# A change to a kernel

A Trainium2 kernel in raw Bass. Each change is traced through the code before it is run; then its result is given, and at the end why.

## The inputs

From the reference program:

~~~python
kernel_name = 'mk_audio_tower_d2_tok_audfeat768_r4_a696b9'
~~~

The reference program's inputs, by name, type and shape:

~~~text
x: float32 [64, 90, 750]
L0_tok_W: float32 [192, 1440]
L0_tok_b: float32 [192]
L0_attn_qkv_weight: float32 [576, 192]
L0_attn_qkv_bias: float32 [576]
L0_attn_proj_weight: float32 [192, 192]
L0_attn_proj_bias: float32 [192]
L0_ffn_gate_w: float32 [192, 4]
L0_ffn_gate_b: float32 [4]
L0_ffn_gate_center: float32 [4]
L0_ffn_w1: float32 [4, 192, 768]
L0_ffn_b1: float32 [4, 768]
L0_ffn_w2: float32 [4, 768, 192]
L0_ffn_b2: float32 [4, 192]
L1_attn_wq: float32 [192, 192]
L1_attn_bq: float32 [192]
L1_attn_wk: float32 [192, 192]
L1_attn_bk: float32 [192]
L1_attn_wv: float32 [192, 192]
L1_attn_bv: float32 [192]
L1_attn_w1: float32 [96, 12]
L1_attn_b1: float32 [96]
L1_attn_w2: float32 [12, 8]
L1_attn_b2: float32 [12]
L1_attn_w3: float32 [48, 1]
L1_attn_b3: float32 [48]
L1_attn_w4: float32 [12, 4]
L1_attn_b4: float32 [12]
L1_ffn_Wg: float32 [192, 8]
L1_ffn_bg: float32 [8]
L1_ffn_W1: float32 [8, 192, 768]
L1_ffn_b1: float32 [8, 768]
L1_ffn_W2: float32 [8, 768, 192]
L1_ffn_b2: float32 [8, 192]
~~~

## The kernel

This version passes the check below. Parts that the changes do not touch are left out, as marked.

~~~python
from contextlib import ExitStack
import concourse.bass as bass
from concourse import mybir
F32 = mybir.dt.float32
BF16 = mybir.dt.bfloat16
I32 = mybir.dt.int32
U32 = mybir.dt.uint32
ALU = mybir.AluOpType
ACT = mybir.ActivationFunctionType
AX = mybir.AxisListType
B, CH, T_IN = 64, 90, 750
PATCH, N = 16, 46
C = 192
CA, CB = C // 2, C // 2
TOK = B * N
GB = 8
G = B // GB
GT = GB * N
H, HD = 12, 16
PAIRS = H // 2
PB = PAIRS // 2
NN = 2 * N
# ... lines 23 to 33 left out
class Tower:
# ... lines 35 to 48 left out
    def constants(self):
        nc = self.nc
        with ExitStack() as ctx:
            made = self.semaphore(ctx, "const_made")
            block = ctx.enter_context(nc.Block())
            ident, head, pairsel = self.ident, self.head_mask, self.pair_rows
            @block.gpsimd
            def _(pool):
# ... lines 57 to 71 left out
                after(pool.affine_select(out=pairsel[:, :], in_=pairsel[:, :], compare_op=ALU.is_ge, fill=0.0,
                                         base=0, pattern=[[1, NN]], channel_multiplier=-N))
                after(pool.affine_select(out=pairsel[:, :], in_=pairsel[:, :], compare_op=ALU.is_ge, fill=0.0,
                                         base=N - 1, pattern=[[-1, NN]], channel_multiplier=N))
# ... lines 76 to 91 left out
    def embed(self):
        nc, inp, hT = self.nc, self.inp, self.hT
        x_d = inp["x"][:, :, 0:N * PATCH]
        with ExitStack() as ctx:
# ... lines 96 to 100 left out
            xs = [sb(f"x_group{i}", [96, GB, N * PATCH]) for i in range(2)]
# ... lines 102 to 113 left out
            def _(sp):
# ... lines 115 to 118 left out
                for s in range(2):
                    sp.dma_start(xs[s][0:CH, :, :], x_d[s * GB:(s + 1) * GB].rearrange("b c t -> c b t"))\
                      .then_inc(x_in[s], 16)
                with sp.Fori(0, G // 2 - 1) as i:
                    for s in range(2):
                        sp.wait_ge(y_done[s], i + 1)
                        sp.dma_start(xs[s][0:CH, :, :],
                                     x_d[bass.ds((i * 2 + 2 + s) * GB, GB)].rearrange("b c t -> c b t"))\
# ... lines 127 to 133 left out
            def _(pe):
# ... lines 135 to 144 left out
                with pe.Fori(0, G // 2) as i:
                    for s in range(2):
# ... lines 147 to 149 left out
                        for k in range(2):
                            cols, rows = seg(k)
                            for p in range(PATCH):
                                mm = pe.matmul(psY[s][k][0:rows, 0:GT], wT[:, p, cols],
                                               xs[s][:, :, p:N * PATCH:PATCH], start=(p == 0), stop=(p == PATCH - 1))
# ... lines 155 to 181 left out
    def layernorm(self, name):
        nc, hT, xT = self.nc, self.hT, self.xT
        with ExitStack() as ctx:
# ... lines 185 to 219 left out
            def _(dve):
# ... lines 221 to 224 left out
                with dve.Fori(0, G // 2) as i:
# ... lines 226 to 232 left out
                    for s in range(2):
# ... lines 234 to 236 left out
                        for k in range(2):
                            dve.tensor_tensor(xT[k][0:CA, bass.ds((i * 2 + s) * GT, GT)], cen[s][k][0:CA, :],
                                              inv[s][0:CA, :], ALU.mult).then_inc(normed[s], 1)
            @block.gpsimd
            def _(pool):
                for s in range(2):
                    pool.sem_inc(squared[s], 2)
                with pool.Fori(0, G // 2) as i:
                    for s in range(2):
                        pool.wait_ge(centred[s], i * 2 + 4)
                        pool.wait_ge(var[s], i + 1)
                        for k in range(2):
                            pool.tensor_tensor(sq[s][k][0:CA, :], cen[s][k][0:CA, :], cen[s][k][0:CA, :],
                                               ALU.mult).then_inc(squared[s], 1)
# ... lines 251 to 264 left out
    def attention0(self):
# ... lines 266 to 268 left out
        HALF = GB // 2
        with ExitStack() as ctx:
# ... lines 271 to 281 left out
            qT, kT = sb("qT", [96, 2, GT]), sb("kT", [96, 2, GT])
            qm = sb("q_masked", [96, 2, 3, GB, NN])
            v = sb("v", [96, GB, C])
            shifted = [sb(f"shifted{e}", [NN, 2, PAIRS, N]) for e in range(2)]
            top = [sb(f"top{e}", [NN, 2, PAIRS]) for e in range(2)]
            total = [sb(f"total{e}", [NN, 2, PAIRS]) for e in range(2)]
            inv_total = [sb(f"inv_total{e}", [NN, 2, PAIRS]) for e in range(2)]
# ... lines 289 to 297 left out
            kept = [sem(f"ring_kept{s}") for s in range(2)]
            xg_made, q_masked = sem("xg_made"), sem("q_masked")
            soft = [sem(f"soft_step{e}") for e in range(2)]
            raised = [sem(f"raised{e}") for e in range(2)]
            p_made = [sem(f"p_made{e}") for e in range(2)]
            p_turned = [sem(f"p_turned{k}") for k in range(2)]
            pT_made = [sem(f"pT_made{k}") for k in range(2)]
            pT_used = [sem(f"pT_used{k}") for k in range(2)]
            o_half, o_kept = sem("o_half"), sem("o_kept")
            block = ctx.enter_context(nc.Block())
            TURNED = 3
            QJOB, KJOB, VJOB, SJOB, PJOB = 0, 1, 2, 4, 8
            per = JOBS // 2
            slot_free = lambda i, job: i * per + job // 2 + 1
            job_full = lambda i, job: i * per + job // 2 + 1
            job_kept = lambda i, job: i * per + job // 2 + 2
            @block.sync
            def _(sp):
                sp.dma_start(w_nat[:, 0:6, :], inp["L0_attn_qkv_weight"].rearrange("(r e) c -> e r c", e=96)).then_inc(w_in, 16)
                sp.dma_start(w_nat[:, 6:8, :], inp["L0_attn_proj_weight"].rearrange("(r e) c -> e r c", e=96)).then_inc(w_in, 16)
                sp.dma_start(wT[1][96:97, 0:3, :], inp["L0_attn_qkv_bias"].rearrange("(a r c) -> a r c", a=1, r=3)).then_inc(rows_in, 16)
                sp.dma_start(wT[1][96:97, 3, :], inp["L0_attn_proj_bias"].rearrange("(a c) -> a c", a=1)).then_inc(rows_in, 16)
            @block.gpsimd
            def _(pool):
                pool.memset(v[:, :, :], 0.0).then_inc(zeroed, 1)
                for k in range(2):
                    pool.memset(pT[k][:, :, :], 0.0).then_inc(zeroed, 1)
                pool.wait_ge(zeroed, 3)
                pool.memset(oT[96:97, 1, :], 1.0).then_inc(zeroed, 1)
                pool.memset(xg[96:97, 1, :], 1.0).then_inc(zeroed, 1)
                pool.wait_ge(zeroed, 5)
                for s in range(2):
                    pool.sem_inc(kept[s], 1)
                pool.wait_ge(x_scaled, 2)
                with pool.Fori(0, G) as i:
                    for s in range(2):
# ... lines 334 to 347 stand in the diff
                for r in range(ROUNDS):
                    if r >= 2:
                        pe.wait_ge(wT_made, 2 * r - 2)
                    srcs = [w_nat[:, 2 * r + a, CA * k:CA * k + CA] for k in range(2) for a in range(2)]
                    self.turn_blocks(pe, psT[r % 2], srcs, 96).then_inc(w_turned, 1)
                pe.wait_ge(w_scaled, 2)
                pe.wait_ge(x_scaled, 2)
                pe.wait_ge(wT_made, 2 * ROUNDS)
                pe.wait_ge(rows_in, 32)
                pe.wait_ge(zeroed, 5)
                for k in range(2):
                    pe.sem_inc(p_turned[k], TURNED)
                    pe.sem_inc(pT_used[k], 1)
                with pe.Fori(0, G) as i:
                    def project(job, what, blocks):
                        pe.wait_ge(kept[job % 2], slot_free(i, job))
                        for j, m in enumerate(blocks):
                            for k in range(2):
                                r = CA + k
                                rhs = oT[0:r, k, :] if what == 3 else xT[k][0:r, bass.ds(i * GT, GT)]
                                mm = pe.matmul(ring[job % 2][0:CA, j, 0:GT], wT[k][0:r, what, CA * m:CA * m + CA], rhs,
                                               start=(k == 0), stop=(k == 1))
                        mm.then_inc(full[job % 2], 1)
                    project(QJOB, 0, [0, 1])
                    project(KJOB, 1, [0, 1])
                    pe.wait_ge(xg_made, i * 2 + 2)
                    for d in range(2):
                        job = VJOB + d
                        pe.wait_ge(kept[job % 2], slot_free(i, job))
                        for n in range(4):
                            b = 4 * d + n
                            for k in range(2):
                                r = CA + k
                                mm = pe.matmul(ring[job % 2][0:N, n // 2, C * (n % 2):C * (n % 2) + C],
                                               xg[0:r, k, N * b:N * b + N], wT[k][0:r, 2, :],
                                               start=(k == 0), stop=(k == 1))
                        mm.then_inc(full[job % 2], 1)
                    def scores(bb):
                        job = SJOB + bb
                        pe.wait_ge(kept[job % 2], slot_free(i, job))
                        for j in range(2):
                            b = 2 * bb + j
                            for pr in range(PAIRS):
                                mm = pe.matmul(ring[job % 2][0:NN, j, N * pr:N * pr + N], qm[:, pr // 3, pr % 3, b, :],
                                               kT[:, pr // 3, N * b:N * b + N], start=True, stop=True)
                        mm.then_inc(full[job % 2], 1)
                    pe.wait_ge(kept[KJOB % 2], job_kept(i, KJOB))
                    pe.wait_ge(q_masked, i * H + H)
                    for m in range(2):
                        pe.wait_ge(pT_made[m], i * GB + 1)
                    scores(0)
                    scores(1)
                    for b in range(GB):
# ... lines 401 to 404 left out
                        for k in range(2):
                            for r in range(3):
                                mm = pe.transpose(psT[k][0:N, NN * r:NN * r + NN],
# ... lines 408 to 413 left out
                        for k in range(2):
                            pe.wait_ge(pT_made[k], i * GB + b + 2)
# ... lines 416 to 424 left out
            def _(act):
# ... lines 426 to 434 left out
                with act.Fori(0, G) as i:
                    act.wait_ge(full[QJOB % 2], job_full(i, QJOB))
                    act.activation(qT[:, :, :], ring[QJOB % 2][0:CA, :, 0:GT], ACT.Copy, scale=HD ** -0.5)\
                       .then_inc(kept[QJOB % 2], 1)
                    for d in range(2):
                        job = VJOB + d
                        act.wait_ge(full[job % 2], job_full(i, job))
                        act.activation(v[0:N, 4 * d:4 * d + 4, :].rearrange("n (j a) c -> n j (a c)", j=2),
                                       ring[job % 2][0:N, :, 0:2 * C], ACT.Copy).then_inc(kept[job % 2], 1)
                    def raise_(bb):
                        act.wait_ge(kept[(SJOB + bb) % 2], job_kept(i, SJOB + bb))
# ... lines 446 to 449 left out
                    for b in range(GB):
                        for k in range(2):
                            act.wait_ge(p_turned[k], i * GB + b + 1 + TURNED)
                            act.wait_ge(pT_used[k], i * GB + b + 1)
                            act.activation(pT[k][0:N, :, :].rearrange("n r m -> n (r m)"), psT[k][0:N, 0:3 * NN], ACT.Copy)\
# ... lines 455 to 458 left out
            def _(dve):
                for k in range(2):
                    dve.tensor_reduce(gmax[:, k:k + 1], xT[k][0:CA, :], AX.X, ALU.max, apply_absolute_value=True)\
                       .then_inc(maxed, 1)
                for r in range(ROUNDS):
                    dve.wait_ge(w_turned, r + 1)
                    for k in range(2):
                        dve.tensor_copy(wT[k][0:CA, r, :], psT[r % 2][0:CA, C * k:C * k + C]).then_inc(wT_made, 1)
                dve.wait_ge(wT_made, 6)
                for k in range(2):
                    dve.tensor_reduce(wmax[:, k:k + 1], wT[k][0:CA, 0:3, :], AX.XY, ALU.max, apply_absolute_value=True)\
                       .then_inc(maxed, 1)
                dve.wait_ge(logs, 2)
                dve.tensor_scalar(expo[:, :], lnw[:, :], -0.65, None, ALU.mult).then_inc(scale_step, 1)
                dve.wait_ge(scale_step, 1)
                dve.scalar_tensor_tensor(out=expo[:, :], in0=lng[:, :], scalar=0.35, in1=expo[:, :], op0=ALU.mult,
                                         op1=ALU.add).then_inc(scale_step, 1)
                dve.wait_ge(raised2, 1)
                dve.tensor_scalar(pow2[:, :].bitcast(I32), raw[:, :].bitcast(I32), 0x7F800000, None, ALU.bitwise_and)\
                   .then_inc(scale_step, 1)
                dve.wait_ge(scale_step, 3)
                dve.tensor_tensor(above[:, :], raw[:, :], pow2[:, :], ALU.subtract).then_inc(scale_step, 1)
                dve.scalar_tensor_tensor(out=below[:, :], in0=pow2[:, :], scalar=2.0, in1=raw[:, :], op0=ALU.mult,
                                         op1=ALU.subtract).then_inc(scale_step, 1)
                dve.wait_ge(scale_step, 5)
                dve.tensor_tensor(up[:, :], above[:, :], below[:, :], ALU.is_gt).then_inc(scale_step, 1)
                dve.wait_ge(scale_step, 6)
                dve.scalar_tensor_tensor(out=scale[:, :], in0=up[:, :], scalar=1.0, in1=pow2[:, :], op0=ALU.add,
                                         op1=ALU.mult).then_inc(scale_step, 1)
                dve.wait_ge(scale_step, 7)
                dve.reciprocal(inv_scale[:, :], scale[:, :]).then_inc(scale_step, 1)
                for k in range(2):
                    dve.tensor_scalar(wT[k][0:CA, 0:3, :], wT[k][0:CA, 0:3, :], scale[:, k:k + 1], None, ALU.mult)\
                       .then_inc(w_scaled, 1)
                dve.wait_ge(scale_step, 8)
                for k in range(2):
                    dve.tensor_scalar(xT[k][0:CA, :], xT[k][0:CA, :], inv_scale[:, k:k + 1], None, ALU.mult)\
# ... lines 496 to 501 stand in the diff
                        e, job, n = bb % 2, SJOB + bb, (i * 2 + bb // 2) * 3
                        src = ring[job % 2][0:NN, :, 0:PAIRS * N].rearrange("m j (p n) -> m j p n", p=PAIRS)
                        dve.wait_ge(full[job % 2], job_full(i, job))
                        dve.wait_ge(p_turned[1], i * GB + 2 * bb + 1)
                        dve.tensor_reduce(top[e][:, :, :], src, AX.X, ALU.max).then_inc(soft[e], 1)
                        dve.wait_ge(soft[e], n + 1)
                        dve.tensor_tensor(shifted[e][:, :, :, :], src,
                                          top[e][:, :, :].rearrange("m j (p a) -> m j p a", a=1).to_broadcast([NN, 2, PAIRS, N]),
                                          ALU.subtract).then_inc(kept[job % 2], 1)
                    def normalise(bb):
                        e, n = bb % 2, (i * 2 + bb // 2) * 3
                        dve.wait_ge(raised[e], i * 2 + bb // 2 + 1)
                        dve.tensor_reduce(total[e][:, :, :], shifted[e][:, :, :, :], AX.X, ALU.add).then_inc(soft[e], 1)
                        dve.wait_ge(soft[e], n + 2)
                        dve.reciprocal(inv_total[e][:, :, :], total[e][:, :, :]).then_inc(soft[e], 1)
                        dve.wait_ge(soft[e], n + 3)
                        dve.tensor_tensor(shifted[e][:, :, :, :], shifted[e][:, :, :, :],
                                          inv_total[e][:, :, :].rearrange("m j (p a) -> m j p a", a=1).to_broadcast([NN, 2, PAIRS, N]),
                                          ALU.mult).then_inc(p_made[e], 1)
                    def keep_outputs(d):
                        for k in range(2):
                            src = psO[k][0:CA, 0:4 * NN].rearrange("c (b s n) -> c b s n", b=4, s=2)
                            dst = oT[0:CA, k, 4 * N * d:4 * N * d + 4 * N].rearrange("c (b n) -> c b n", b=4)
                            dve.wait_ge(pT_used[k], i * GB + 4 * d + 4 + 1)
                            dve.tensor_scalar(dst, src[:, :, 0, :], self.half_mask[0:CA, 0:1], None, ALU.mult)\
                               .then_inc(o_half, 1)
                            dve.wait_ge(o_half, i * 4 + 2 * d + k + 1)
                            dve.scalar_tensor_tensor(out=dst, in0=src[:, :, 1, :], scalar=self.half_mask[0:CA, 1:2],
                                                     in1=dst, op0=ALU.mult, op1=ALU.add).then_inc(o_kept, 1)
                    shift(0)
                    shift(1)
                    normalise(0)
                    shift(2)
                    normalise(1)
                    shift(3)
                    normalise(2)
# ... lines 538 to 540 left out
                    for m in range(2):
# ... lines 542 to 544 left out
                        dve.tensor_tensor(h_at, h_at, ring[job % 2][0:CA, 0, 0:GT], ALU.add).then_inc(kept[job % 2], 1)
    def attention1(self):
        nc, inp, hT, xT = self.nc, self.inp, self.hT, self.xT
        JOBS = 36
        QJOB, KJOB, VJOB, AJOB = 0, 2, 10, 12
        NC = 22
        W2, B2, W3, B3, W4, B4 = 0, 8, 9, 13, 17, 21
        HB = H // 2
        KR = 96 + HB
        HALF = 4
        with ExitStack() as ctx:
# ... lines 556 to 559 left out
            kmixT = [sb(f"kmixT{k}", [97, O1, C]) for k in range(2)]
            wide = sb("conv_wide", [NN, PAIRS, NC])
            kmix = sb("kmix", [KR, 2, GB, O1, N])
            qm = sb("q_masked", [KR, 2, 3, GB, NN])
            qT, xg = sb("qT", [96, 2, GT]), sb("xg", [97, 2, GT])
            v, aT = sb("v", [96, GB, C]), sb("aT", [96, GB, NN])
            ring = [ps(f"ring{s}", [128, 2, 512]) for s in range(2)]
            psT = [ps(f"turn{h}", [128, 512]) for h in range(2)]
            psO = ps("o", [128, 2, 512])
            self.attention1_weights(wT, kmixT, wide, kmix, qm, qT, xg, v, aT, ring, psT)
            maps = [sb(f"maps{s}", [NN, GB, O1, N]) for s in range(2)]
            mid = [sb(f"mid{s}", [NN, GB, N]) for s in range(2)]
            fine = [sb(f"fine{s}", [NN, O3, GT]) for s in range(2)]
            amap = [sb(f"amap{s}", [NN, GB, N]) for s in range(2)]
            full = [sem(f"ring_full{s}") for s in range(2)]
            kept = [sem(f"ring_kept{s}") for s in range(2)]
            xg_made, q_masked = sem("xg_made"), sem("q_masked")
            mid_step, mid_made = sem("mid_step"), sem("mid_made")
            fine_made = sem("fine_made")
            amap_step, amap_made = sem("amap_step"), sem("amap_made")
            turned = [sem(f"turned{h}") for h in range(2)]
            aT_made = [sem(f"aT_made{h}") for h in range(2)]
            o_done = [sem(f"o_done{h}") for h in range(2)]
            o_half, o_kept = sem("o_half"), sem("o_kept")
            block = ctx.enter_context(nc.Block())
            per = JOBS // 2
            slot_free = lambda i, job: i * per + job // 2 + 1
            job_full = lambda i, job: i * per + job // 2 + 1
            job_kept = lambda i, job: i * per + job // 2 + 2
            const = lambda p, c: wide[:, p, c:c + 1]
            @block.gpsimd
            def _(pool):
                for s in range(2):
                    pool.sem_inc(kept[s], 1)
                with pool.Fori(0, G) as i:
                    for s in range(2):
# ... lines 596 to 609 stand in the diff
                    pe.sem_inc(turned[h], 2)
                    pe.sem_inc(o_done[h], 1)
                with pe.Fori(0, G) as i:
                    x_at = bass.ds(i * GT, GT)
                    for m in range(2):
                        job = QJOB + m
                        pe.wait_ge(kept[job % 2], slot_free(i, job))
                        for k in range(2):
                            r = CA + k
                            mm = pe.matmul(ring[job % 2][0:CA, 0, 0:GT], wT[k][0:r, 0, CA * m:CA * m + CA],
                                           xT[k][0:r, x_at], start=(k == 0), stop=(k == 1))
                        mm.then_inc(full[job % 2], 1)
                    for o in range(O1):
                        job = KJOB + o
                        pe.wait_ge(kept[job % 2], slot_free(i, job))
                        for m in range(2):
                            for k in range(2):
                                r = CA + k
                                mm = pe.matmul(ring[job % 2][0:CA, m, 0:GT], kmixT[k][0:r, o, CA * m:CA * m + CA],
                                               xT[k][0:r, x_at], start=(k == 0), stop=(k == 1))
                        mm.then_inc(full[job % 2], 1)
                    pe.wait_ge(xg_made, i * 2 + 2)
                    for d in range(2):
                        job = VJOB + d
                        pe.wait_ge(kept[job % 2], slot_free(i, job))
                        for n in range(4):
                            b = 4 * d + n
                            for k in range(2):
                                r = CA + k
                                mm = pe.matmul(ring[job % 2][0:N, n // 2, C * (n % 2):C * (n % 2) + C],
                                               xg[0:r, k, N * b:N * b + N], wT[k][0:r, 1, :],
                                               start=(k == 0), stop=(k == 1))
                        mm.then_inc(full[job % 2], 1)
                    def first_maps(p, bb):
                        job = AJOB + 4 * p + bb
                        pe.wait_ge(kept[job % 2], slot_free(i, job))
                        for j in range(2):
                            b = 2 * bb + j
                            mm = pe.matmul(ring[job % 2][0:NN, j, 0:O1 * N], qm[:, p // 3, p % 3, b, :],
                                           kmix[:, p // 3, b, :, :], start=True, stop=True)
                        mm.then_inc(full[job % 2], 1)
                    def turn(p, product_first):
                        for h in range(2):
                            for b in range(4 * h, 4 * h + 4):
                                at = psT[h][0:N, NN * (b % 4):NN * (b % 4) + NN]
# ... lines 655 to 659 left out
                    def turn_waits(p):
                        pe.wait_ge(amap_made, i * PAIRS + p + 1 + 2)
                        for h in range(2):
                            pe.wait_ge(aT_made[h], i * PAIRS + p + 1)
                    def outputs(p):
# ... lines 665 to 667 left out
                        for h in range(2):
                            pe.wait_ge(aT_made[h], i * PAIRS + p + 2)
# ... lines 670 to 673 left out
                    for k in range(2):
                        pe.wait_ge(kept[k], job_kept(i, VJOB + k))
                    pe.wait_ge(q_masked, i * H + H)
                    for p in range(PAIRS):
# ... lines 678 to 687 left out
                    for p in (PAIRS - 2, PAIRS - 1):
# ... lines 689 to 692 left out
            def _(act):
                act.sem_inc(fine_made, 2 * O3)
                with act.Fori(0, G) as i:
                    for m in range(2):
                        job = QJOB + m
                        act.wait_ge(full[job % 2], job_full(i, job))
                        act.activation(qT[:, m, :], ring[job % 2][0:CA, 0, 0:GT], ACT.Copy, scale=C ** -0.5)\
                           .then_inc(kept[job % 2], 1)
                    for o in range(0, O1, 2):
                        job = KJOB + o
                        act.wait_ge(full[job % 2], job_full(i, job))
                        act.activation(kmix[0:CA, :, :, o, :], ring[job % 2][0:CA, :, 0:GT].rearrange("c k (b n) -> c k b n", b=GB),
                                       ACT.Copy).then_inc(kept[job % 2], 1)
                    for d in range(2):
                        job = VJOB + d
                        act.wait_ge(full[job % 2], job_full(i, job))
                        act.activation(v[0:N, 4 * d:4 * d + 4, :].rearrange("n (j a) c -> n j (a c)", j=2),
                                       ring[job % 2][0:N, :, 0:2 * C], ACT.Copy).then_inc(kept[job % 2], 1)
                    def third(p):
                        act.wait_ge(mid_made, i * PAIRS + p + 1 + 2)
                        act.wait_ge(amap_made, i * PAIRS + p + 1)
                        for j in range(O3):
                            act.activation(fine[p % 2][:, j, :], mid[p % 2][:, :, :].rearrange("m b n -> m (b n)"), ACT.Relu,
                                           bias=const(p, B3 + j), scale=const(p, W3 + j)).then_inc(fine_made, 1)
                    for p in range(PAIRS):
                        act.wait_ge(mid_made, i * PAIRS + p + 1)
                        for bb in range(4):
                            job = AJOB + 4 * p + bb
                            act.wait_ge(full[job % 2], job_full(i, job))
                            act.activation(maps[p % 2][:, 2 * bb:2 * bb + 2, :, :].rearrange("m j o n -> m j (o n)"),
                                           ring[job % 2][0:NN, :, 0:O1 * N], ACT.Relu).then_inc(kept[job % 2], 1)
                            if bb == 1 and p >= 1:
                                third(p - 1)
                    third(PAIRS - 1)
            @block.vector
            def _(dve):
                dve.sem_inc(mid_made, 2)
                dve.sem_inc(amap_made, 2)
                dve.sem_inc(o_kept, 2)
# ... lines 732 to 737 stand in the diff
                        dve.tensor_copy(kmix[0:CA, :, :, o, :], ring[job % 2][0:CA, :, 0:GT].rearrange("c k (b n) -> c k b n", b=GB))\
                           .then_inc(kept[job % 2], 1)
                    def second(p):
                        m = maps[p % 2]
                        for s in range(2):
                            dve.wait_ge(kept[s], job_kept(i, AJOB + 4 * p + 2 + s))
                        dve.wait_ge(fine_made, (i * PAIRS + p) * O3 + O3)
                        for o in range(O1):
                            n = (i * PAIRS + p) * (O1 - 1) + o
                            if o == 0:
                                ins = dve.tensor_scalar(mid[p % 2][:, :, :], m[:, :, 0, :], const(p, W2), const(p, B2), ALU.mult, ALU.add)
                            else:
                                dve.wait_ge(mid_step, n)
                                ins = dve.scalar_tensor_tensor(out=mid[p % 2][:, :, :], in0=m[:, :, o, :], scalar=const(p, W2 + o),
                                                               in1=mid[p % 2][:, :, :], op0=ALU.mult, op1=ALU.add)
                            ins.then_inc(mid_step if o < O1 - 1 else mid_made, 1)
                    def fourth(p):
                        f = fine[p % 2]
                        out = amap[p % 2][:, :, :].rearrange("m b n -> m (b n)")
                        dve.wait_ge(fine_made, (i * PAIRS + p) * O3 + O3 + 2 * O3)
                        dve.wait_ge(turned[1], i * PAIRS + p + 1)
                        for j in range(O3):
                            n = (i * PAIRS + p) * (O3 - 1) + j
                            if j == 0:
                                ins = dve.tensor_scalar(out, f[:, 0, :], const(p, W4), const(p, B4), ALU.mult, ALU.add)
                            else:
                                dve.wait_ge(amap_step, n)
                                ins = dve.scalar_tensor_tensor(out=out, in0=f[:, j, :], scalar=const(p, W4 + j), in1=out,
                                                               op0=ALU.mult, op1=ALU.add)
                            ins.then_inc(amap_step if j < O3 - 1 else amap_made, 1)
                    def keep_turned(p):
                        for h in range(2):
                            dve.wait_ge(turned[h], i * PAIRS + p + 1 + 2)
                            dve.wait_ge(o_done[h], i * PAIRS + p + 1)
                            dve.tensor_copy(aT[0:N, 4 * h:4 * h + 4, :].rearrange("n b m -> n (b m)"), psT[h][0:N, 0:4 * NN])\
                               .then_inc(aT_made[h], 1)
                    def keep_outputs(k):
                        for h in range(2):
                            src = psO[0:CA, h, 0:4 * NN].rearrange("c (b s n) -> c b s n", b=4, s=2)
                            dst = hT[k][0:CA, bass.ds(i * GT + h * (GT // 2), GT // 2)].rearrange("c (b n) -> c b n", b=4)
                            dve.wait_ge(o_done[h], i * PAIRS + 3 * k + 3 + 1)
                            dve.scalar_tensor_tensor(out=dst, in0=src[:, :, 0, :], scalar=self.half_mask[0:CA, 0:1], in1=dst,
                                                     op0=ALU.mult, op1=ALU.add).then_inc(o_half, 1)
                            dve.wait_ge(o_half, i * 4 + 2 * k + h + 1)
                            dve.scalar_tensor_tensor(out=dst, in0=src[:, :, 1, :], scalar=self.half_mask[0:CA, 1:2], in1=dst,
                                                     op0=ALU.mult, op1=ALU.add).then_inc(o_kept, 1)
                    for p in range(PAIRS):
                        if p == PAIRS - 1:
# ... lines 786 to 791 left out
                    keep_turned(PAIRS - 2)
                    fourth(PAIRS - 1)
                    keep_turned(PAIRS - 1)
                    keep_outputs(1)
    def attention1_weights(self, wT, kmixT, wide, kmix, qm, qT, xg, v, aT, ring, psT):
        nc, inp = self.nc, self.inp
        HB, KR = H // 2, 96 + H // 2
        NC = wide.shape[2]
        with ExitStack() as ctx:
# ... lines 801 to 806 left out
            conv = sb("conv", [2, PAIRS, NC])
            small = sb("small", [HB, 3, 96])
# ... lines 809 to 839 left out
            def _(pe):
# ... lines 841 to 846 left out
                pe.transpose(bank[0:HB, 0, 0:96], self.head_mask[0:96, 0:HB], self.ident[0:96, 0:96])
                for k in range(2):
                    mm = pe.transpose(bank[0:HB, 0, 96 + 96 * k:192 + 96 * k], w1_nat[:, HB * k:HB * k + HB], self.ident[0:96, 0:96])
# ... lines 850 to 855 left out
                pe.matmul(ring[1][0:NN, 0, 0:PAIRS * NC], self.pair_rows[:, :], conv[:, :, :], start=True, stop=True)\
# ... lines 857 to 869 left out
            def _(dve):
# ... lines 871 to 876 left out
                dve.tensor_copy(small[:, :, :].rearrange("h a e -> h (a e)"), ring[0][0:HB, 0, 0:288]).then_inc(small_made, 1)
# ... lines 878 to 880 left out
                dve.tensor_copy(wide[:, :, :].rearrange("m p c -> m (p c)"), ring[1][0:NN, 0, 0:PAIRS * NC]).then_inc(wide_made, 1)
                dve.wait_ge(spread_made, 1)
                dve.wait_ge(diag_made, 1)
                for k in range(2):
                    for o in range(O1):
                        ins = dve.tensor_tensor(mixer[:, k, o, :, :], spread[:, k, :, o:o + 1].to_broadcast([96, H, HD]),
                                                diag[:, :].rearrange("p (a d) -> p a d", a=1).to_broadcast([96, H, HD]), ALU.mult)
                        ins.then_inc(mixer_made, 1)
                dve.wait_ge(b1_in, 16)
                for k in range(2):
                    for b in range(GB):
                        dve.tensor_copy(kmix[96:KR, k, b, :, :],
                                        b1_rows[96:KR, k, :].rearrange("h (o n) -> h o n", n=1).to_broadcast([HB, O1, N])).then_inc(rows_made, 1)
                    for h in range(HB):
                        dve.tensor_copy(qm[96:KR, k, h // 2, :, :].rearrange("c b (s n) -> c b s n", s=2)[:, :, h % 2, :],
                                        self.ident[96:KR, 96 + h:97 + h].rearrange("c (b n) -> c b n", b=1).to_broadcast([HB, GB, N]))\
# ... lines 897 to 923 left out
    def route(self, name, E, TOPK, tiles, gate_w, gate_b, centre, pos, weight, expert_of, h_rows, sorted_x, loads):
# ... lines 925 to 927 left out
        S = len(sources)
        with ExitStack() as ctx:
# ... lines 930 to 954 left out
            psP, psC = ps("before", [128, 512]), ps("counts", [128, 512])
# ... lines 956 to 966 left out
            def _(sp):
# ... lines 968 to 972 left out
                sp.dma_start(sorted_x.rearrange("(t p) c -> p t c", p=128),
                             self.zeros[:, :].rearrange("p (t c) -> p t c", t=1).to_broadcast([128, tiles, C])).then_inc(cleared, 16)
# ... lines 975 to 1054 left out
            def _(dve):
# ... lines 1056 to 1061 left out
                over_e = lambda m: m[:, :].rearrange("p (j a) -> p j a", a=1).to_broadcast([128, RT, E])
                over_j = lambda m: m[:, :].rearrange("p (a e) -> p a e", a=1).to_broadcast([128, RT, E])
# ... lines 1064 to 1085 left out
                for t in range(TOPK):
                    step(dve.tensor_reduce(best[t][:, :], score[:, :, :], AX.X, ALU.max))
                    step(dve.tensor_tensor(work[:, :, :], score[:, :, :], over_e(best[t]), ALU.is_equal))
                    step(dve.tensor_tensor(work[:, :, :], work[:, :, :], over_j(e_code), ALU.mult))
                    step(dve.tensor_reduce(code[:, :], work[:, :, :], AX.X, ALU.min))
                    step(dve.tensor_tensor(pick[t][:, :, :], over_e(code), over_j(e_code), ALU.is_equal))
                    step(dve.tensor_tensor(pick[t][:, :, :], pick[t][:, :, :],
                                           self.row_valid[:, :, :].rearrange("p g (q a) -> p (g q) a", a=1).to_broadcast([128, RT, E]),
                                           ALU.mult))
                    if t < TOPK - 1:
                        step(dve.scalar_tensor_tensor(out=score[:, :, :], in0=pick[t][:, :, :], scalar=-3.0e38,
                                                      in1=score[:, :, :], op0=ALU.mult, op1=ALU.add))
                if TOPK == 2:
# ... lines 1099 to 1103 left out
                    step(dve.tensor_tensor(weight[1][:, :], weight[1][:, :], weight[0][:, :], ALU.mult))
# ... lines 1105 to 1129 left out
                step(dve.tensor_scalar(starts[:, :], starts[:, :], 128.0, None, ALU.mult))
# ... lines 1131 to 1133 left out
                for t in range(TOPK):
                    step(dve.tensor_tensor(work[:, :, :], row_of[:, :, :], pick[t][:, :, :], ALU.mult))
# ... lines 1136 to 1139 left out
                step(dve.tensor_tensor(passed[:, :, :], t_index[:, :].rearrange("p (t a) -> p t a", a=1).to_broadcast(in_t),
                                       end[:, :].rearrange("p (a e) -> p a e", a=1).to_broadcast(in_t), ALU.is_ge))
                step(dve.tensor_reduce(count_of[:, :], passed[:, :, :], AX.X, ALU.add))
                step(dve.tensor_scalar(expert_of[:, :], count_of[:, :], float(E - 1), None, ALU.min))
    def run_experts(self, name, E, tiles, func, w1, w2, b2, expert_of, weights_in, sorted_x, sorted_y):
        nc = self.nc
        BODY = (tiles - 2) // 2
        with ExitStack() as ctx:
# ... lines 1148 to 1199 left out
            def _(pe):
                def turn_x(n, s):
                    pe.wait_ge(x_in[s], n * 16 + 16)
                    for k in range(2):
                        mm = pe.transpose(psX[0:CA, s, 128 * k:128 * k + 128], x_in_buf[s][:, CA * k:CA * k + CA], self.ident[:, :])
                    mm.then_inc(x_turned[s], 1)
                def expert(n, s):
                    return pe.value_load(expert_of[0:1, bass.ds(n * 2 + s, 1)], min_val=0, max_val=E - 1)
                def first_product(n, s):
                    e = expert(n, s)
                    pe.wait_ge(x_kept[s], n + 1)
                    for half in range(2):
                        for k in range(2):
                            r = CA + k
                            mm = pe.matmul(psH[s][:, half, 0:F // 2], xt[s][0:r, k, :],
                                           w1[k][0:r, :, :].rearrange("c e f -> c (e f)")[:, bass.ds(e * F + half * (F // 2), F // 2)],
                                           start=(k == 0), stop=(k == 1))
                    mm.then_inc(h_done[s], 1)
                def turn_hidden(n, s):
                    pe.wait_ge(h_kept[s], n + 1)
                    for q in range(FC):
                        mm = pe.transpose(psT[:, q // 3, 128 * (q % 3):128 * (q % 3) + 128], hid[s][:, 128 * q:128 * q + 128],
                                          self.ident[:, :])
                    mm.then_inc(t_done[s], 1)
                def second_product(n, s):
                    e = expert(n, s)
                    pe.wait_ge(y_kept[1 - s], n + 1 + s)
                    pe.wait_ge(t_kept[s], n + 1)
                    for q in range(FC):
                        pe.matmul(psY[:, s, 0:C], hidT[:, q, :],
                                  w2[:, :, :, :].rearrange("p e q c -> p (e q c)")[:, bass.ds(e * (FC * C) + q * C, C)],
                                  start=(q == 0), stop=False)
                    pe.matmul(psY[:, s, 0:C], self.ones[0:1, 0:128], b2[:, :, :].rearrange("a e c -> a (e c)")[:, bass.ds(e * C, C)],
                              start=False, stop=True).then_inc(y_done[s], 1)
                pe.wait_ge(weights_in, 16 * (4 + E))
                pe.wait_ge(ones_made, 2)
                turn_x(0, 0)
                pe.wait_ge(x_kept[0], 1)
# ... lines 1238 to 1253 stand in the diff
                def step(n, s):
                    act.wait_ge(h_done[s], n + 1)
                    act.activation(hid[s][:, :].rearrange("p (a f) -> p a f", a=2), psH[s][:, :, 0:F // 2], func).then_inc(h_kept[s], 1)
                over_tiles(act, 0, step, tiles // 2, tiles)
            @block.vector
            def _(dve):
                def keep_x(n, s):
                    dve.wait_ge(x_turned[s], n + 1)
                    dve.tensor_copy(xt[s][0:CA, :, :], psX[0:CA, s, :].rearrange("c (k p) -> c k p", k=2)).then_inc(x_kept[s], 1)
                def keep_hidden(n, s):
                    dve.wait_ge(t_done[s], n + 1)
                    dve.tensor_copy(hidT[:, :, :].rearrange("f (a q) p -> f a (q p)", a=2), psT[:, :, 0:384]).then_inc(t_kept[s], 1)
                def keep_y(n, s):
                    dve.wait_ge(y_done[s], n + 1)
                    dve.wait_ge(y_out[s], n * 16 + 16)
                    dve.tensor_copy(y[s][:, :], psY[:, s, 0:C]).then_inc(y_kept[s], 1)
                for s in range(2):
                    dve.sem_inc(y_kept[s], 1)
                    dve.sem_inc(y_out[s], 16)
                keep_x(0, 0)
                keep_x(0, 1)
                def step(n, s):
                    keep_hidden(n, s)
                    keep_x(n + 1, s)
                    keep_y(n, s)
                over_tiles(dve, 0, step, BODY, tiles - 2)
                for t in range(tiles - 2, tiles):
                    keep_hidden(t // 2, t % 2)
                    keep_y(t // 2, t % 2)
    def gather(self, name, TOPK, pos, weight, h_rows, sorted_y):
        nc, hT = self.nc, self.hT
        with ExitStack() as ctx:
            sb = lambda n, shape, dt=F32: ctx.enter_context(nc.sbuf_tensor(f"{name}_{n}", shape, dt))
            sem = lambda n: self.semaphore(ctx, f"{name}_{n}")
            got = [sb(f"got{t}", [128, RT, C]) for t in range(TOPK)]
            psG = [ctx.enter_context(nc.psum_tensor(f"{name}_back{s}", [128, 512], F32)) for s in range(2)]
            back = [sem(f"back{s}") for s in range(2)]
# ... lines 1291 to 1325 left out
            else:
                @block.vector
                def _(dve):
                    for j in range(RT):
# ... lines 1330 to 1332 left out
                        dve.scalar_tensor_tensor(out=got[0][0:r, j, :], in0=got[0][0:r, j, :], scalar=weight[0][0:r, j:j + 1],
                                                 in1=h_rows[0:r, j, :], op0=ALU.mult, op1=ALU.add).then_inc(mixed, 1)
                        if j >= 1:
# ... lines 1336 to 1338 left out
                            dve.scalar_tensor_tensor(out=got[1][0:rf, finish, :], in0=got[1][0:rf, finish, :],
                                                     scalar=weight[1][0:rf, finish:finish + 1],
                                                     in1=got[0][0:rf, finish, :], op0=ALU.mult, op1=ALU.add).then_inc(summed, 1)
                    dve.wait_ge(mixed, RT)
                    dve.scalar_tensor_tensor(out=got[1][0:ROWS[2], RT - 1, :], in0=got[1][0:ROWS[2], RT - 1, :],
                                             scalar=weight[1][0:ROWS[2], RT - 1:RT],
                                             in1=got[0][0:ROWS[2], RT - 1, :], op0=ALU.mult, op1=ALU.add).then_inc(summed, 1)
# ... lines 1346 to 1354 left out
def build(nc, inp, out):
    with ExitStack() as ctx:
# ... lines 1357 to 1365 left out
        t.head_mask = sb("head_mask", [128, 8])
# ... lines 1367 to 1392 left out
def kernel(**inputs):
# ... lines 1394 to 1403 left out
    out = nc.dram_tensor("out_0", (B, N, C), F32, kind="ExternalOutput").ap()
# ... lines 1405 to 1407 left out
~~~

## The check

Each version is built for the chip and then run in the instruction-level simulator with its race detector on. The run must end, and the outputs must be finite and agree with the reference within bounds. A version can fail by a data race, a semaphore race, a deadlock, NaN or inf, wrong values, a read of memory that it has not written, or a refusal by the build. The simulator fills memory that was never written with NaN and refuses most reads of bytes that still belong to an earlier tile.

## Change 1, to the kernel above

~~~diff
--- before.py
+++ after.py
@@ -334,14 +334,6 @@
                         pool.wait_ge(kept[s], i * per + 1)
                     for k in range(2):
                         pool.tensor_copy(xg[0:CA, k, :], xT[k][0:CA, bass.ds(i * GT, GT)]).then_inc(xg_made, 1)
-                    pool.wait_ge(kept[QJOB % 2], job_kept(i, QJOB))
-                    for k in range(2):
-                        for h in range(PAIRS):
-                            pool.tensor_tensor(
-                                qm[:, k, h // 2, :, :].rearrange("c b (s n) -> c b s n", s=2)[:, :, h % 2, :],
-                                qT[:, k, :].rearrange("c (b n) -> c b n", b=GB),
-                                self.head_mask[0:96, h:h + 1].rearrange("c (b n) -> c b n", b=1)
-                                    .to_broadcast([96, GB, N]), ALU.mult).then_inc(q_masked, 1)
             @block.tensor
             def _(pe):
                 pe.wait_ge(w_in, 32)
@@ -496,6 +488,13 @@
                        .then_inc(x_scaled, 1)
                 dve.sem_inc(o_kept, 2)
                 with dve.Fori(0, G) as i:
+                    dve.wait_ge(kept[QJOB % 2], job_kept(i, QJOB))
+                    for k in range(2):
+                        for h in range(PAIRS):
+                            dve.tensor_scalar(
+                                qm[:, k, h // 2, :, :].rearrange("c b (s n) -> c b s n", s=2)[:, :, h % 2, :],
+                                qT[:, k, :].rearrange("c (b n) -> c b n", b=GB), self.head_mask[0:96, h:h + 1], None,
+                                ALU.mult).then_inc(q_masked, 1)
                     dve.wait_ge(full[KJOB % 2], job_full(i, KJOB))
                     dve.tensor_copy(kT[:, :, :], ring[KJOB % 2][0:CA, :, 0:GT]).then_inc(kept[KJOB % 2], 1)
                     def shift(bb):
@@ -596,14 +595,6 @@
                         pool.wait_ge(kept[s], i * per + 1)
                     for k in range(2):
                         pool.tensor_copy(xg[0:CA, k, :], xT[k][0:CA, bass.ds(i * GT, GT)]).then_inc(xg_made, 1)
-                    for k in range(2):
-                        pool.wait_ge(kept[(QJOB + k) % 2], job_kept(i, QJOB + k))
-                        for h in range(HB):
-                            pool.tensor_tensor(
-                                qm[0:CA, k, h // 2, :, :].rearrange("c b (s n) -> c b s n", s=2)[:, :, h % 2, :],
-                                qT[:, k, :].rearrange("c (b n) -> c b n", b=GB),
-                                self.head_mask[0:96, h:h + 1].rearrange("c (b n) -> c b n", b=1)
-                                    .to_broadcast([96, GB, N]), ALU.mult).then_inc(q_masked, 1)
             @block.tensor
             def _(pe):
                 for h in range(2):
@@ -732,6 +723,13 @@
                 for h in range(2):
                     dve.sem_inc(aT_made[h], 1)
                 with dve.Fori(0, G) as i:
+                    for k in range(2):
+                        dve.wait_ge(kept[(QJOB + k) % 2], job_kept(i, QJOB + k))
+                        for h in range(HB):
+                            dve.tensor_scalar(
+                                qm[0:CA, k, h // 2, :, :].rearrange("c b (s n) -> c b s n", s=2)[:, :, h % 2, :],
+                                qT[:, k, :].rearrange("c (b n) -> c b n", b=GB), self.head_mask[0:96, h:h + 1], None,
+                                ALU.mult).then_inc(q_masked, 1)
                     for o in range(1, O1, 2):
                         job = KJOB + o
                         dve.wait_ge(full[job % 2], job_full(i, job))
@@ -1238,16 +1236,16 @@
                 turn_x(0, 1)
                 first_product(0, 0)
                 def step(n, s):
+                    turn_hidden(n, s)
                     first_product(n + s, 1 - s)
-                    turn_hidden(n, s)
                     turn_x(n + 1, s)
                     second_product(n, s)
                 over_tiles(pe, 0, step, BODY, tiles - 2)
                 for t in range(tiles - 2, tiles):
                     n, s = t // 2, t % 2
+                    turn_hidden(n, s)
                     if t + 1 < tiles:
                         first_product(n + s, 1 - s)
-                    turn_hidden(n, s)
                     second_product(n, s)
             @block.scalar
             def _(act):
~~~

### Trace

1. The diff, in order.
 - attention0, gpsimd: removes the wait on `kept[QJOB % 2]` and twelve `tensor_tensor` writes of `qm` with their `q_masked` increments.
 - attention0, vector: adds at the loop head the same wait and twelve `tensor_scalar` writes of `qm` from `qT`, with `head_mask[0:96, h:h + 1]` as scalar.
 - attention1, gpsimd: removes the two waits and twelve writes of `qm[0:CA, ...]`.
 - attention1, vector: adds them before the odd `kmix` copies.
 - run_experts, tensor: moves `turn_hidden(n, s)` ahead of `first_product(n + s, 1 - s)` in the loop and the tail. This touches psT, psH, psX, hid, hidT, xt and the h, t and x semaphores.

2. Operands of the new instruction. The output `qm[:, k, h // 2, :, :]` split with s=2 and indexed at `h % 2` is [96, 8, 46]. The input `qT[:, k, :]` is 368 elements as [96, 8, 46]. The scalar is [96, 1], from a tensor made as `sb("head_mask", [128, 8])`, and h stays at or below 5. All three are in SBUF from partition 0. The argument form matches `dve.tensor_scalar(dst, src[:, :, 0, :], self.half_mask[0:CA, 0:1], None, ALU.mult)`. Could this be the two-input hang on VectorE? The Trainium skill's VectorE page needs an instruction with two SBUF tensor inputs in different quadrants. Here there is one tensor input, and everything starts in quadrant 0. Output and input do not overlap, so a two-port mode is harmless too.

3. Coverage of `qm`. k in 0..1, h // 2 in 0..2 and h % 2 in 0..1 reach all twelve half blocks, each once. The product is the same arithmetic as before. In attention1 rows 96:KR of `qm` come from `attention1_weights` and stay untouched by `0:CA`.

4. attention0, is `qT` ready when VectorE reads it? The projection jobs are PJOB 8 and 9 (`for m in range(2)`), so JOBS is 10 and per is 5. Trip 0: `pool.sem_inc(kept[s], 1)` gives 1. PE meets `slot_free(0, 0)` = 1 and raises `full[0]` to 1; ScalarE writes `qT` and raises `kept[0]` to 2. VectorE waits for `job_kept(0, 0)` = 2. Could another increment supply that 2? The next on that slot is VJOB, job 2, whose matmuls wait for `slot_free(0, 2)` = 2. No. At i=3 the wait is 17, at i=7 it is 37. Each needs all five jobs of every earlier trip plus the new QJOB, and the slot handshake keeps them serial.

5. Is `qm` still read by PE when VectorE overwrites it on trip i+1? The wait stands on ScalarE's copy for trip i+1, which waits for `full[0]` from QJOB of i+1. PE issues that after all `scores` of trip i, and the skill's TensorE page says matmuls complete in program order. Closed by `act.wait_ge(full[QJOB % 2], job_full(i, QJOB))`.

6. Can ScalarE overwrite `qT` while VectorE still reads it? ScalarE needs QJOB of i+1, and PE reaches it after `pe.wait_ge(q_masked, i * H + H)`. Trip 0 asks for 12, which is 2 times PAIRS; trip 7 asks for 96. Every mask instruction has finished by then.

7. Does moving the work onto VectorE close a cycle in attention0? VectorE at the loop head needs only QJOB's copy, which needs PE and ScalarE. PE's QJOB of i+1 needs slot 0 freed by PJOB, which VectorE does at the tail of trip i. Then KJOB goes through slot 1, already free; VectorE reaches its `kT` copy after the masks and frees slot 1 for job 3. ScalarE's V copies need no masks. PE waits for `q_masked` before `scores(0)`, and VectorE waits for scores only in `shift(0)`, after the masks. No cycle.

8. What did GpSimd lose? The removed wait also held back its next trip. Its `xg` copies remain behind `pool.wait_ge(kept[s], i * per + 1)` for both slots: trip 1 asks 6 and 6, so V jobs 2 and 3 of trip 0 have been kept and PE has read `xg`. `xg_made` cannot run ahead either: trip 1's copies come after PE passed its wait for 2, since V jobs follow it.

9. attention1 values. O1 is 8 from QJOB 0, KJOB 2, VJOB 10, and per is 18. VectorE waits for `kept[0]` and `kept[1]` at 2 on trip 0, 56 on trip 3 and 128 on trip 7. Jobs 0 and 1 are both kept by ScalarE, each writing `qT[:, m, :]`; k=0 reads half 0 and k=1 reads half 1. On slot 1 the next increment is job 3 by VectorE itself, later in its queue. Nothing else can meet the waits.

10. attention1, reuse and progress. PE's trip i+1 starts after all `first_maps` of trip i, so `full` for jobs 0 and 1 covers the reads of `qm`. `pe.wait_ge(q_masked, i * H + H)` covers VectorE's reads of `qT`: HB is 6, so 12 increments a trip. Might the head wait stall VectorE against something ScalarE needs? ScalarE's jobs 0, 1 and 2 need nothing from VectorE's trip i+1; job 4 is on slot 0, but PE issues job 3 and then job 5 on slot 1, which needs VectorE's copy of job 3. That follows the masks, which need only jobs 0 and 1. ScalarE's trip i ends with `third(PAIRS - 1)`, fed by `second` in VectorE's trip i, before the new head. No cycle. GpSimd's `xg` copy is held by 18i+1 on both slots.

11. run_experts, with tile t = 2n+s. New PE order in step t: turn_hidden(t), first_product(t+1), turn_x(t+2), second_product(t). Step 0: `first_product(0, 0)` precedes the loop, ScalarE then raises `h_kept[0]` to 1, and turn_hidden(0) passes. Step 1 waits for `h_kept[1]` = 1, fed by first_product(1) in step 0. Step 4 waits for `h_kept[0]` = 3, fed by step 3. No stall.

12. Could turn_hidden(t) overwrite psT before VectorE has copied tile t-1? second_product(t-1) ended the previous step with `pe.wait_ge(t_kept[s], n + 1)`. Could keep_hidden(t) overwrite `hidT` too early? It waits for `t_done` of t, behind second_product(t-1) on PE, whose matmuls complete in order.

13. psH and `hid`. first_product(t+1) overwrites the slot of tile t-1, whose ScalarE read was covered by `h_kept` in turn_hidden(t-1). ScalarE writes `hid` for t+1 after `h_done` of t+1, behind the transposes of t-1. Both orders survive.

14. psX. `psX[0:CA, s, :]` splits into 2 by 128, so both halves form one 2 KiB bank, where the skill's PSUM page makes disjoint columns collide. turn_x(t+2) therefore needs keep_x(t+1) finished. `pe.wait_ge(x_kept[s], n + 1)` inside first_product(t+1) still precedes turn_x(t+2). Now only turn_hidden(t) may overlap keep_x(t+1): it writes the separate tensor psT, read as `psT[:, :, 0:384]`. The psT declaration is left out; psH takes four banks, psX one, psY at least one, and psT's two halves fit in the remaining two. No shared bank is visible.

15. `xt`: keep_x(t+2) writes slot s after `x_turned` of t+2, behind first_product(t) and first_product(t+1). psY still has its `y_kept[1 - s]` wait. Tail: at t=tiles-2, turn_hidden, first_product(tiles-1), second_product; keep_x(tiles-1) came from VectorE's step tiles-3. At t=tiles-1 only turn_hidden and second_product run. Counts stay equal.

16. Weighing. No fault was found. The riskiest new access is VectorE's write of `qm` at the head of trip i+1 against PE's score reads, closed by the chain from `kept[QJOB % 2]` through ScalarE's `full` wait to PE order. The second is the psX bank, closed by `x_kept` in first_product before turn_x. What remains is the left-out declarations. The forecast is a pass.

Verdict before the run: it passes the check (chance of passing: 93 in 100).

### Result

The version passed the check.

## Why change 1 passed

A near version failed with a data race:

~~~text
PsumBankConflict: PSUM bank conflict (core 0): PE WRITE(ffn0_ps_x_turned) and the earlier DVE READ(ffn0_ps_x_turned) both use PSUM bank 0, partitions 0-31, and nothing orders them: the earlier instruction is DVE instruction #523 and engine PE is only synchronized with DVE instructions through #522.
Prior Instruction I-2337 : DVE TensorCopy wait:S[ffn0_x_turned1]>=1 out=[dt.float32@ffn0_xt1_set:[[256, 96], [1, 256]]] in=[dt.float32@ffn0_ps_x_turned_set+256:[[512, 96], [1, 256]]]  update:S[ffn0_x_kept1]++1
[cut]
~~~

From that version to this one:

~~~diff
--- before.py
+++ after.py
@@ -1238,6 +1238,6 @@
                 def step(n, s):
                     turn_hidden(n, s)
+                    first_product(n + s, 1 - s)
                     turn_x(n + 1, s)
-                    first_product(n + s, 1 - s)
                     second_product(n, s)
                 over_tiles(pe, 0, step, BODY, tiles - 2)
~~~

The riskiest place is the bank shared by the two slots of `psX`. In the message the source lies at `+256` with a row pitch of 512 fp32, so both slots fill one 2 KiB bank. `turn_x(n + 1, s)` writes slot s while VectorE may still be reading slot 1 - s in `keep_x`.

The protecting line is `pe.wait_ge(x_kept[s], n + 1)` inside `first_product`. In step 0, `first_product(0, 1)` waits for `x_kept[1]` to reach 1, and only then does `turn_x(1, 0)` write. The near version put `turn_x` first. Before that write PE had waited only for `x_kept[0]`. The message names the DVE copy that waits for `S[ffn0_x_turned1]>=1` and raises `x_kept1`, which is `keep_x(0, 1)`. PE was synchronized only through #522, and the copy is #523. The PE instruction is cut off, but it is likely `turn_x(1, 0)`.

The deciding rule is on the skill's PSUM page and in the message: two engines must not touch one bank and quadrant at once, even at disjoint columns. Moving `turn_hidden` ahead of `first_product` leaves the wait before `turn_x`. The mask writes on VectorE hold through the `kept` wait at the loop head, PE's `q_masked` wait and the ScalarE copy's `full` wait.

On a chip. No chip run of this version is shown, and a pass in the simulator leaves that open.

The trace in hindsight. The forecast was right, and step 14 decided it by naming the `psX` bank and the wait that guards it.

Step 14 is false in "Now only turn_hidden(t) may overlap keep_x(t+1)": `second_product(t-1)` can overlap it too, since the last VectorE work it waits for is `keep_hidden(t-1)`, which precedes that copy. It writes `psY`, so the conclusion stands.

Step 7 is false in "ScalarE's V copies need no masks": job 3 uses slot 1, freed by the `kT` copy that now follows the masks. No cycle results.

The bank counts for psH, psY and psT in step 14 rested on left-out declarations. The pass settles that the build accepted the allocation and that the checker found no conflict.

To carry over. When PE work is reordered around a write to a PSUM bank shared by two slots, check that the wait on the other slot's reader still precedes the write, even if that wait sits inside a different helper such as `first_product`.
